# A change to a kernel

A Trainium2 kernel in raw Bass. Each change is traced through the code before it is run; then its result is given, and at the end why.

## The inputs

From the reference program:

~~~python
kernel_name = 'mk_adaln_d1_jaxref_r8_660649'
_drawn_inputs = setup_inputs
def setup_inputs(seed: int=0):
    np.random.seed(seed)
    _w = jnp.asarray
    def _L0_attn_setup():
        import jax, jax.numpy as jnp
        import numpy as np
        B, L, C = (4, 128, 128)
        H = 8
        D = C // H
        MAX_SAMPLES = 32
        HALF_S = MAX_SAMPLES // 2
        S = 2 * HALF_S + 1
        K = 64
        MAX_FREQ = 16.0
        MIN_FREQ = 1.0
        def _silu(v):
            return v * jax.nn.sigmoid(v)
        key = jax.random.key(seed)
        ks = jax.random.split(key, 6)
        x = jax.random.normal(ks[0], (B, L, C), dtype=jnp.float32)
        wave_w = jax.random.normal(ks[1], (2 * H, C), dtype=jnp.float32) * 0.02
        wave_b = jnp.zeros((2 * H,), dtype=jnp.float32)
        kernel_w = jax.random.normal(ks[2], (H * K, C), dtype=jnp.float32) * (0.1 / np.sqrt(C))
        kernel_b = jnp.zeros((H * K,), dtype=jnp.float32)
        out_w = jax.random.normal(ks[3], (C, C), dtype=jnp.float32) * (0.1 / np.sqrt(C))
        return {'x': x, 'wave_w': wave_w, 'wave_b': wave_b, 'kernel_w': kernel_w, 'kernel_b': kernel_b, 'out_w': out_w}
    _L0_attn_in = _L0_attn_setup()
    def _L0_ffn_setup():
        import jax, jax.numpy as jnp
        import numpy as np
        TOP_K = 2
        key = jax.random.key(seed)
        ks = jax.random.split(key, 5)
        B, S, H, E = (2, 128, 128, 8)
        return {'hidden_states': jax.random.normal(ks[0], (B, S, H), dtype=jnp.float32), 'router_w': jax.random.normal(ks[1], (E, H), dtype=jnp.float32) * 0.02, 'router_b': jax.random.normal(ks[2], (E,), dtype=jnp.float32) * 0.02, 'expert_w': jax.random.normal(ks[3], (E, H, H), dtype=jnp.float32) * 0.02, 'expert_b': jax.random.normal(ks[4], (E, H), dtype=jnp.float32) * 0.02}
    _L0_ffn_in = _L0_ffn_setup()
    _L0_c = _w((lambda *s: np.random.randn(*s).astype(np.float32) * 0.05)(16, 128))
    _L0_wmod = _w((lambda *s: np.random.randn(*s).astype(np.float32) * 0.05)(128, 6 * 128) * 128 ** (-0.5))
    _d = {'L0_attn_x': _L0_attn_in['x'], 'L0_attn_wave_w': _L0_attn_in['wave_w'], 'L0_attn_wave_b': _L0_attn_in['wave_b'], 'L0_attn_kernel_w': _L0_attn_in['kernel_w'], 'L0_attn_kernel_b': _L0_attn_in['kernel_b'], 'L0_attn_out_w': _L0_attn_in['out_w'], 'L0_ffn_router_w': _L0_ffn_in['router_w'], 'L0_ffn_router_b': _L0_ffn_in['router_b'], 'L0_ffn_expert_w': _L0_ffn_in['expert_w'], 'L0_ffn_expert_b': _L0_ffn_in['expert_b'], 'L0_c': _L0_c, 'L0_wmod': _L0_wmod}
    _x0 = _d['L0_attn_x']
    _d['L0_attn_x'] = jax.random.normal(jax.random.fold_in(jax.random.key(seed), 1), (16, 256, 128), dtype=_x0.dtype)
    del _x0
    return _d
def setup_inputs(seed=0):
    import zlib
    import numpy as np
    out = dict(_drawn_inputs(seed))
    spreads = {'L0_attn_wave_b': (0.0, 0.8), 'L0_attn_kernel_b': (0.0, 0.8)}
    factors = {'L0_attn_wave_w': 8.0,
     'L0_attn_kernel_w': 8.0,
     'L0_attn_out_w': 8.0,
     'L0_ffn_router_b': 2.758,
     'L0_ffn_expert_b': 8.0}
    for name, (base, spread) in spreads.items():
        noise = np.random.default_rng([zlib.crc32(name.encode()), seed]).standard_normal(out[name].shape)
        drawn = base * np.exp(spread * noise) if base else spread * noise
        out[name] = jnp.asarray(drawn.astype(out[name].dtype))
    for name, factor in factors.items():
        out[name] = (out[name] * factor).astype(out[name].dtype)
    return out
~~~

## The kernel

This version passes the check below. Parts that the changes do not touch are left out, as marked.

~~~python
from contextlib import ExitStack
import numpy as np
import concourse.bass as bass
from concourse import mybir
ALU = mybir.AluOpType
ACT = mybir.ActivationFunctionType
AX = mybir.AxisListType
F32 = mybir.dt.float32
BF16 = mybir.dt.bfloat16
I16 = mybir.dt.int16
P = 128
B, L, C = 16, 256, 128
LT = L // P
H, D = 8, 16
S, HALF = 33, 16
E = 8
EPS = 1e-5
NP = 3
NW = H * S
HG = 3
NG = -(-H // HG)
UNITS = ((0, 1),) + tuple((i, 2) for i in range(1, B - 1, 2)) + ((B - 1, 1),)
NU = len(UNITS)
BT = 2 * LT
BLK = 6
# ... lines 26 to 28 left out
NGRID = 50
WIDE = 64
ROWS = H + 1
RW = ROWS * S
MW = NB * BLK
END, FAR = 19, 10
# ... lines 35 to 37 left out
def constants():
# ... lines 39 to 46 left out
    pad = np.zeros(END - FAR, np.float32)
    ends = np.stack([np.concatenate([-s[:END], s[S - FAR:], pad]), np.concatenate([s[S - END:], -s[:FAR], pad])])
    sign = np.array([[-1.0, 1.0], [1.0, -1.0]], np.float32)
    edge = np.array([[1.0, 2.0 - L], [2.0 - L, 1.0]], np.float32)
    for name, v in (("ends", ends), ("sign", sign), ("edge", edge)):
        c[name] = np.broadcast_to(np.tile(v.reshape(LT, -1), (BT // LT, 1)).reshape(1, -1), (P, v.size * BT // LT)).astype(np.float32)
    c["lcol"] = (np.arange(P)[:, None] + P * (np.arange(BT)[None, :] % LT)).astype(np.float32)
    c["erow"] = np.broadcast_to(np.arange(NP * E, dtype=np.float32) % E, (P, NP * E)).copy()
    c["pmask"] = (np.arange(NP * E)[:, None] // E == np.arange(NP)[None, :]).astype(np.float32)
    bits = np.repeat(np.array([1 << k for k, _, _ in STAGES], np.int16), NGRID)
# ... lines 57 to 63 stand in the diff
    "experts": (NP * E, [("eb", C), ("pmask", NP)]),
}
def build(nc, t):
    ctx = ExitStack()
    with ctx:
# ... lines 69 to 72 left out
        def sem(name):
            return ctx.enter_context(nc.semaphore(name))
        packs, at = {}, {}
# ... lines 76 to 83 left out
        ident, xrow, off, lcol, erow = (at[n] for n in ("ident", "xrow", "off", "lcol", "erow"))
        ends = at["ends"].rearrange("p (a s) -> p a s", s=2 * END)
        sign, edge = (at[n].rearrange("p (a e) -> p a e", e=2) for n in ("sign", "edge"))
        jcol = at["jcol"].rearrange("p (a j) -> p a j", j=NGRID)
        owT, rwT, eb, pmask = (at[n] for n in ("owT", "rwT", "eb", "pmask"))
        weT = at["weT"].rearrange("p (e c) -> p e c", e=E)
        bits = sb("bits", [P, len(STAGES), NGRID], I16)
        proj = sb("proj", [P, RW])
        kbl = sb("kbl", [NP, RW]); kbr = sb("kbr", [NP, RW]); kbs = sb("kbs", [NP, NP, RW], BF16)
        kbt = sb("kbt", [NP, 2, RW], BF16); kbp = sb("kbp", [NP, RW], BF16)
        one = sb("one", [NP, P], BF16)
        rb = sb("rb", [P, E])
        ebr = sb("ebr", [NP * E, C]); ebs = sb("ebs", [NP * E, NP, C], BF16)
        ebt = sb("ebt", [NP * E, 2, C], BF16); ebp = sb("ebp", [NP * E, C], BF16)
# ... lines 98 to 100 left out
        wmod = sb("wmod", [P, 6 * C])
        modT = sb("modT", [P, 6, B])
# ... lines 103 to 128 left out
        h2T = sb("h2T", [P, BT * P]); h2L = sb("h2L", [P, L])
        lg = sb("lg", [P, BT, E]); top = sb("top", [P, BT, E]); topi = sb("topi", [P, BT, E], mybir.dt.uint32)
        hit = sb("hit", [P, BT, 2, NP * E]); mk = sb("mk", [P, BT, NP * E])
        mkT = sb("mkT", [NP * E, BT * P], BF16); mkL = sb("mkL", [NP * E, L], BF16)
        mkb = [sb(f"mkb{i}", [P, E, BT * P], BF16) for i in range(2)]
        hm = [sb(f"hm{i}", [P, E, L]) for i in range(2)]
        moeT = sb("moeT", [P, BT * P])
        scratch = nc.dram_tensor("mask_rows", (2, E, BT * P), BF16, kind="Internal").ap()
        pT = [bank("pT0"), bank("pT1")]
        pR = [bank("pR0"), bank("pR1")]
        pX = bank("pX")
# ... lines 140 to 146 stand in the diff
        d_out = sem("d_out")
        g_zero = sem("g_zero"); v_zero = sem("v_zero")
        v_kbp = sem("v_kbp"); v_ebp = sem("v_ebp"); v_modT = sem("v_modT"); v_gate = sem("v_gate")
        a_silc = sem("a_silc"); t_mod = sem("t_mod")
        v_bs1 = sem("v_bs1"); v_mv1 = sem("v_mv1"); v_sq1 = sem("v_sq1")
        g_ve1 = sem("g_ve1"); g_rs1 = sem("g_rs1"); a_xn1 = sem("a_xn1")
        a_mu2 = sem("a_mu2"); a_sq2 = sem("a_sq2"); g_ve2 = sem("g_ve2"); g_rs2 = sem("g_rs2"); a_xn2 = sem("a_xn2")
        g_nm1 = sem("g_nm1"); g_nm2 = sem("g_nm2")
        t_xT = sem("t_xT"); a_hT = sem("a_hT"); t_hb = sem("t_hb"); a_hs = sem("a_hs")
        t_row = sem("t_row"); a_row = sem("a_row"); a_th = sem("a_th")
        v_sum = sem("v_sum"); v_fp = sem("v_fp"); v_inv = sem("v_inv"); v_lin = sem("v_lin"); a_u = sem("a_u"); a_uR = sem("a_uR")
        v_eI = sem("v_eI"); v_sc = sem("v_sc"); v_sf = sem("v_sf"); v_near = sem("v_near")
        v_mask = sem("v_mask"); v_lps = sem("v_lps"); v_lpe = sem("v_lpe"); v_pe = sem("v_pe"); v_kap = sem("v_kap")
        a_abs = sem("a_abs"); a_c = sem("a_c"); v_prod = sem("v_prod")
        v_net = sem("v_net"); v_mult = sem("v_mult"); v_end = sem("v_end"); v_endw = sem("v_endw")
        t_A = sem("t_A"); a_A = sem("a_A"); t_ao = sem("t_ao"); a_ao = sem("a_ao"); t_y = sem("t_y"); a_y = sem("a_y")
        a_g = sem("a_g"); t_g = sem("t_g"); v_x2 = sem("v_x2")
        t_x2T = sem("t_x2T"); a_h2T = sem("a_h2T"); t_lg = sem("t_lg"); v_lg = sem("v_lg")
        v_top = sem("v_top"); v_topi = sem("v_topi"); v_hit = sem("v_hit"); v_mk = sem("v_mk")
        t_mk = sem("t_mk"); a_mk = sem("a_mk"); t_mb = sem("t_mb"); v_hm = sem("v_hm")
        t_moe = sem("t_moe"); a_moe = sem("a_moe"); t_out = sem("t_out"); v_out = sem("v_out")
        block = ctx.enter_context(nc.Block())
        N_ZERO = 6
        LAST = NU - 1
        LATE = NU - 2
        def spread(ap, shape, axis):
            return ap.unsqueeze(axis).to_broadcast(shape)
        def run(i, lag, stage, *args):
            if 0 <= i + lag < NU:
                stage(i + lag, *args)
        def second(i, lag, stage, *args):
            if 0 <= i + lag < NU and UNITS[i + lag][1] == 2:
                stage(i + lag, *args)
        def before(n):
            return UNITS[n][0] if n < NU else B
        def tiles(n):
            return LT * UNITS[n][1]
# ... lines 184 to 196 left out
        def late_image(n, b):
            return before(n) + b - before(LATE)
        def masked_before(img):
            return img + 3 * max(img - before(LATE), 0)
        def scale_of(k, n, b):
            return modT[:, k, before(n) + b:before(n) + b + 1]
        def start_of(n, bt, rows, s0, s1):
            c0 = SHIFT[bt % LT]
            return T[n % 2][:, bt, rows, c0 + s0:c0 + s1]
        @block.sync
        def _(sp):
# ... lines 208 to 220 stand in the diff
                    return
                w = tiles(n) * P
                sp.wait_ge(a_mk, n + 1)
                if n >= 2:
                    sp.wait_ge(d_mkb[n % 2], 16 * (n // 2))
                sp.dma_start(scratch[n % 2][:, 0:w], mkT[0:E, 0:w]).then_inc(d_mk, 16)
                sp.wait_ge(d_mk, 16 * (n + 1))
                if n >= 2:
                    sp.wait_ge(v_hm, before(n - 1))
                sp.dma_start(mkb[n % 2][:, :, 0:w], spread(scratch[n % 2][:, 0:w], [P, E, w], 0)).then_inc(d_mkb[n % 2], 16)
            def store(n):
                sp.wait_ge(v_out, n + 1)
                sp.dma_start(rows_of("out", n), of_x(n)).then_inc(d_out, 16)
# ... lines 234 to 236 left out
            sp.wait_ge(d_out, 16 * NU)
        @block.gpsimd
        def _(pool):
            nc.gpsimd.memset(mhalf[:, :], -0.5).then_inc(g_zero, 1)
            nc.gpsimd.memset(proj[:, NW + 2 * H:RW], 0.0).then_inc(g_zero, 1)
            nc.gpsimd.memset(kbl[:, NW + 2 * H:RW], 0.0).then_inc(g_zero, 1)
# ... lines 243 to 246 left out
            def rstd(n, sq, ve, done, rs, out, mu, nm, last):
                w = tiles(n)
                nc.gpsimd.tensor_scalar(ve[:, 0:w], sq[:, 0:w], 1.0 / C, EPS, ALU.mult, ALU.add).then_inc(done, 1)
                pool.wait_ge(done, n + 1)
# ... lines 251 to 262 left out
                rstd(n, sq2, ve2, g_ve2, rs2, g_rs2, mu2, nm2, g_nm2)
            for i in range(-2, NU + 2):
                run(i, 2, rstd1)
                run(i, -1, rstd2)
# ... lines 267 to 282 stand in the diff
                act.wait_ge(meant, count)
                for bt in range(w):
                    ins = nc.scalar.activation(junk[:, bt, :], of_x(n)[:, bt, :], ACT.Square, bias=mu[:, bt:bt + 1],
                                               accum_out=sq[:, bt:bt + 1])
                ins.then_inc(done, 1)
            def stats2(n):
# ... lines 289 to 293 left out
            def normal(n, ready, xn, rs, nm, done):
                act.wait_ge(ready, n + 1)
                for bt in range(tiles(n)):
                    ins = nc.scalar.activation(xn[:, bt, :], of_x(n)[:, bt, :], ACT.Identity,
                                               bias=nm[:, bt:bt + 1], scale=rs[:, bt:bt + 1])
                ins.then_inc(done, 1)
# ... lines 300 to 304 left out
            def norm2(n):
                normal(n, g_nm2, xn2, rs2, nm2, a_xn2)
            def front_hT(n):
                if n == 0:
                    act.wait_ge(v_modT, 2)
                act.wait_ge(t_xT, n + 1)
                if n > 0:
                    act.wait_ge(t_row, LT * before(n))
                    act.wait_ge(t_hb, n)
# ... lines 314 to 321 stand in the diff
                        act.wait_ge(g_zero, N_ZERO)
                    act.wait_ge(t_row, g + 1)
                    if n >= 2 and bt == 0:
                        act.wait_ge(v_mult, LT * before(n - 1))
                    nc.scalar.activation(start_of(n, bt, slice(0, ROWS), 0, S),
                                         pR[g % 2][:, 0:RW].rearrange("p (h s) -> p h s", s=S), ACT.Silu).then_inc(a_row, 1)
            def front_hs(n):
                w = tiles(n)
                act.wait_ge(t_hb, n + 1)
                if n >= 2:
                    act.wait_ge(t_ao, before(n - 1))
                dst = hs[n % 2][:, 0:w, :, :].rearrange("p t (j a) (q d) -> p (t j) (a q) d", a=2, q=2)[:, :, 0:4:3, :]
                nc.scalar.activation(dst, pX[:, 0:w * C].rearrange("p (x a d) -> p x a d", a=2, d=D), ACT.Copy).then_inc(a_hs, 1)
            def front_wave(n):
                act.wait_ge(a_row, LT * before(n + 1))
                if n > 0:
                    act.wait_ge(v_sum, n)
                for q in range(LT):
                    own = slice(q, tiles(n), LT)
                    wave = T[n % 2][:, own, H, SHIFT[q]:SHIFT[q] + 2 * H]
                    nc.scalar.activation(th[:, own, 0, :], wave[:, :, 0:H], ACT.Tanh, scale=0.5)
                    ins = nc.scalar.activation(th[:, own, 1, :], wave[:, :, H:2 * H], ACT.Tanh)
                ins.then_inc(a_th, 1)
            def front_u(n):
                if n == 0:
                    act.wait_ge(d_early, 16)
                act.wait_ge(v_lin, n + 1)
                for bt in range(tiles(n)):
                    ins = nc.scalar.activation(u[:, bt, :], xrow, ACT.Identity, bias=nlf[:, bt:bt + 1],
                                               scale=invf[:, bt:bt + 1])
                ins.then_inc(a_u, 1)
                act.wait_ge(a_u, n + 1)
# ... lines 354 to 369 stand in the diff
                if n > 0:
                    act.wait_ge(t_ao, before(n - 1) + min(b, UNITS[n - 1][1] - 1) + 1)
                for m in halves:
                    for j in range(H // 2):
                        k = 4 * m + j
                        act.wait_ge(t_A, 8 * img + k + 1)
                        nc.scalar.activation(A[b][:, m, 2 * j:2 * j + 2, :].rearrange("p h l -> p (h l)"), pT[k % 2][:, :],
                                             ACT.Copy).then_inc(a_A, 1)
            def mid_ao(n):
                w = tiles(n) * P
                act.wait_ge(t_ao, before(n + 1))
# ... lines 381 to 383 left out
            def mid_y(n):
                w = tiles(n) * P
# ... lines 386 to 389 left out
            def mid_gate(n):
                if n == 0:
                    act.wait_ge(v_gate, 3)
                act.wait_ge(a_y, n + 1)
                for b in range(UNITS[n][1]):
                    nc.scalar.activation(y[:, b * L:(b + 1) * L], y[:, b * L:(b + 1) * L], ACT.Copy,
# ... lines 396 to 401 stand in the diff
                for b in range(UNITS[n][1]):
                    nc.scalar.activation(h2T_of(n)[:, b * L:(b + 1) * L], pX[:, b * L:(b + 1) * L], ACT.Identity,
                                         bias=scale_of(3, n, b), scale=scale_of(4, n, b)).then_inc(a_h2T, 1)
            def back_mk(n):
                w = tiles(n) * P
                act.wait_ge(t_mk, n + 1)
                if 0 < n < LAST:
                    act.wait_ge(t_moe, before(n))
                    act.wait_ge(d_mk, 16 * n)
                nc.scalar.activation(mkT_of(n)[:, 0:w], pL[0:NP * E, 0:w], ACT.Copy).then_inc(a_mk, 1)
            def back_moe(n):
                if n > 0:
                    act.wait_ge(t_out, n)
                act.wait_ge(t_moe, before(n + 1))
                for b in range(UNITS[n][1]):
# ... lines 417 to 433 stand in the diff
                run(i, -2, back_moe)
# ... lines 435 to 464 stand in the diff
                dve.wait_ge(done, 2)
# ... lines 466 to 471 stand in the diff
                                               ALU.mult, ALU.add).then_inc(done, 1)
                dve.wait_ge(done, 6)
                nc.vector.scalar_tensor_tensor(out, parts[:, 2, :], of_part[:, 2:3], sums_[:, 1, :],
                                               ALU.mult, ALU.add).then_inc(done, 1)
            def start():
                nc.vector.memset(warm[:, :], 0.0).then_inc(v_zero, 1)
# ... lines 478 to 498 stand in the diff
                nc.vector.tensor_scalar(gaT[:, :, :], gaT[:, :, :], 0.25, None, ALU.max).then_inc(v_gate, 1)
                dve.wait_ge(v_gate, 2)
                nc.vector.scalar_tensor_tensor(gate, gsT[:, :, :], -1.0, gaT[:, :, :], ALU.add, ALU.mult).then_inc(v_gate, 1)
            def stats1(n):
                w = tiles(n)
                dve.wait_ge(d_x[n], 16)
                for bt in range(w):
                    ins = nc.vector.bn_stats(st1[:, bt, :], of_x(n)[:, bt, :])
                ins.then_inc(v_bs1, 1)
                dve.wait_ge(v_bs1, n + 1)
                for bt in range(w):
                    ins = nc.vector.bn_aggr(mv1[:, bt, :], st1[:, bt, :])
                ins.then_inc(v_mv1, 1)
                dve.wait_ge(v_mv1, n + 1)
                if n > 0:
                    dve.wait_ge(g_nm1, n)
                nc.vector.tensor_scalar(mu1[:, 0:w], mv1[:, 0:w, 0], -1.0, None, ALU.mult)
                nc.vector.tensor_scalar(sq1[:, 0:w], mv1[:, 0:w, 1], float(C), None, ALU.mult).then_inc(v_sq1, 1)
# ... lines 517 to 522 stand in the diff
                nc.vector.scalar_tensor_tensor(lp[:, 0:w], sums[:, 0:w, 1], PHASE / H, lcol[:, 0:w], ALU.mult,
                                               ALU.add).then_inc(v_fp, 1)
                dve.wait_ge(v_fp, n + 1)
                nc.vector.reciprocal(invf[:, 0:w], f[:, 0:w]).then_inc(v_inv, 1)
                dve.wait_ge(v_inv, n + 1)
                nc.vector.scalar_tensor_tensor(nlf[:, 0:w], lp[:, 0:w], -1.0, invf[:, 0:w], ALU.mult, ALU.mult).then_inc(v_lin, 1)
            def ends_of(n):
                w = tiles(n)
                nc.vector.tensor_tensor(lps[:, 0:w, :], spread(lp[:, 0:w], [P, w, 2], 2), sign[:, 0:w, :],
                                        ALU.mult).then_inc(v_lps, 1)
                nc.vector.tensor_tensor(fe[:, 0:w, :], spread(f[:, 0:w], [P, w, 2 * END], 2), ends[:, 0:w, :], ALU.mult)
                dve.wait_ge(v_lps, n + 1)
                nc.vector.tensor_tensor(lpe[:, 0:w, :], lps[:, 0:w, :], edge[:, 0:w, :], ALU.add).then_inc(v_lpe, 1)
                dve.wait_ge(v_lpe, n + 1)
                both = fe[:, 0:w, :].rearrange("p a (e s) -> p a e s", e=2)
                nc.vector.tensor_tensor(both, both,
                                        spread(lpe[:, 0:w, :], [P, w, 2, END], 3), ALU.add).then_inc(v_pe, 1)
                dve.wait_ge(v_pe, n + 1)
                nc.vector.tensor_scalar(kap[:, 0:w, :, :], both, 0.0, 1.0, ALU.max, ALU.min).then_inc(v_kap, 1)
            def grid(n):
# ... lines 543 to 547 left out
                nc.vector.scalar_tensor_tensor(eI[:, 0:w, :], uR[:, 0:w, :], ROUND, jcol[:, 0:w, :], ALU.subtract,
                                               ALU.add).then_inc(v_eI, 1)
                nc.vector.tensor_scalar(sc[:, 0:w, :], uR[:, 0:w, 0:NB], ROUND, -float(HALF), ALU.subtract, ALU.max).then_inc(v_sc, 1)
                dve.wait_ge(v_eI, n + 1)
                nc.vector.tensor_tensor(mask[:, :, 0:w, :], spread(eI[:, 0:w, :], [P, nk, w, NGRID], 1),
                                        spread(bits[:, :, :], [P, nk, w, NGRID], 2), ALU.bitwise_and).then_inc(v_mask, 1)
                dve.wait_ge(v_sc, n + 1)
                nc.vector.scalar_tensor_tensor(sf[:, 0:w, :], sc[:, 0:w, :], float(HALF), u[:, 0:w, 0:NB],
# ... lines 556 to 562 stand in the diff
                for k in stages:
                    bit, j0, j1 = STAGES[k]
                    if k == 0:
                        dve.wait_ge(v_mask, n + 1)
# ... lines 567 to 569 left out
                    w = tiles(n)
                    rows = T[n % 2][:, 0:w, 0:H, :]
# ... lines 572 to 574 left out
            def products(n):
                dve.wait_ge(v_kap, n + 1)
                dve.wait_ge(a_row, LT * before(n + 1))
                for q in range(LT):
                    own = slice(q, tiles(n), LT)
# ... lines 580 to 585 left out
            def sum_ends(n):
# ... lines 587 to 589 left out
                nc.vector.tensor_reduce(endw[:, 0:w, 1, :], prodF[:, 0:w, :, :], AX.X, ALU.add).then_inc(v_endw, 1)
            def spread_out(n, b):
# ... lines 592 to 595 left out
                if n > 0:
                    dve.wait_ge(t_A, 8 * (before(n - 1) + min(b, UNITS[n - 1][1] - 1) + 1))
                for bt in range(2 * b, 2 * b + 2):
                    nc.vector.tensor_tensor(
# ... lines 600 to 602 left out
                        ALU.mult).then_inc(v_mult, 1)
                dve.wait_ge(v_mult, LT * (img + 1))
# ... lines 605 to 609 left out
            def residual(n):
# ... lines 611 to 617 left out
            def route(n):
                w = tiles(n)
                if n == 0:
                    dve.wait_ge(d_late, 32)
                dve.wait_ge(t_lg, n + 1)
                nc.vector.tensor_tensor(lg[:, 0:w, :], pL[:, 0:w * E].rearrange("p (a e) -> p a e", e=E),
                                        spread(rb[:, :], [P, w, E], 1), ALU.add).then_inc(v_lg, 1)
# ... lines 625 to 633 left out
                nc.vector.tensor_tensor(hit[:, 0:w, :, :], spread(spread(erow, [P, 2, NP * E], 1), [P, w, 2, NP * E], 1),
                                        spread(topi[:, 0:w, 0:2], [P, w, 2, NP * E], 3), ALU.is_equal).then_inc(v_hit, 1)
# ... lines 636 to 638 left out
                nc.vector.tensor_tensor(mk[:, 0:w, :], hit[:, 0:w, 0, :], hit[:, 0:w, 1, :], ALU.add).then_inc(v_mk, 1)
            def masked(n, b):
                dve.wait_ge(a_h2T, before(n) + b + 1)
                if n > 0:
                    dve.wait_ge(t_moe, before(n - 1) + min(b, UNITS[n - 1][1] - 1) + 1)
                own = h2T_of(n)[:, b * L:(b + 1) * L]
                if n >= LATE:
                    for k in range(4):
                        dve.wait_ge(t_mb, 4 * late_image(n, b) + k + 1)
                        nc.vector.tensor_tensor(hm[b][:, 2 * k:2 * k + 2, :],
                                                mask_bank(k)[:, :].rearrange("p (e l) -> p e l", e=2),
                                                spread(own, [P, 2, L], 1), ALU.mult).then_inc(v_hm, 1)
                    return
                if b == 0:
                    dve.wait_ge(d_mkb[n % 2], 16 * (n // 2 + 1))
                nc.vector.tensor_tensor(hm[b][:, :, :], mkb[n % 2][:, :, b * L:(b + 1) * L],
                                        spread(own, [P, E, L], 1), ALU.mult).then_inc(v_hm, 1)
            def total(n):
                dve.wait_ge(t_out, n + 1)
                nc.vector.tensor_tensor(of_x(n), moe_bank(n)[:, 0:tiles(n) * C].rearrange("p (a c) -> p a c", c=C),
# ... lines 659 to 677 stand in the diff
                run(i, 0, spread_out, 0)
                run(i, 1, grid)
                run(i, -1, route)
                second(i, 0, spread_out, 1)
# ... lines 682 to 692 stand in the diff
            route(LATE)
            total(LATE - 1)
            masked(LATE, 0)
            route(LAST)
            masked(LATE, 1)
            masked(LAST, 0)
            total(LATE)
            total(LAST)
        @block.tensor
        def _(pe):
            mm = nc.tensor.matmul
            def warm_up(count):
                for _ in range(count):
                    mm(pE[:, :], warm[:, 0:P], warm[:, :], start=True, stop=True)
# ... lines 707 to 717 stand in the diff
                    pe.wait_ge(a_hs, n)
                if n > 2:
                    pe.wait_ge(a_h2T, before(n - 2))
# ... lines 721 to 731 stand in the diff
                        pe.wait_ge(a_row, g - 1)
                    dst = pR[g % 2][:, 0:RW]
                    mm(dst, one[:, :], kbp[:, :], start=True, stop=False)
                    pe.wait_ge(a_hT, before(n) + bt // 2 + 1)
                    if g == 0:
                        pe.wait_ge(d_proj, 48)
                        pe.wait_ge(g_zero, 2)
                    mm(dst, hT[:, bt * P:(bt + 1) * P], proj[:, :], start=False, stop=True).then_inc(t_row, 1)
            def front_hb(n):
                pe.wait_ge(a_hT, before(n + 1))
# ... lines 742 to 744 left out
            def mid_A(n, b, m):
                img = before(n) + b
                if m == 0:
                    pe.wait_ge(v_end, img + 1)
                for j in range(H // 2):
                    k = 4 * m + j
                    if 8 * img + k >= 2:
                        pe.wait_ge(a_A, 8 * img + k - 1)
                    for a in range(2):
                        for i in range(LT):
                            c0 = (2 * a + i) * P
                            ins = nc.tensor.transpose(pT[k % 2][:, c0:c0 + P],
                                                      AT[:, 2 * b + i, 2 * j + a, m * P:(m + 1) * P], ident)
                    ins.then_inc(t_A, 1)
# ... lines 759 to 772 left out
            def mid_y(n):
                w = tiles(n) * P
                if n == 0:
                    pe.wait_ge(d_late, 32)
                pe.wait_ge(a_ao, n + 1)
                mm(pY[:, 0:w], owT, aoT[:, 0:w], start=True, stop=True).then_inc(t_y, 1)
            def mid_gate(n):
                pe.wait_ge(a_g, before(n + 1))
                for bt in range(tiles(n)):
                    ins = nc.tensor.transpose(pY[:, bt * C:(bt + 1) * C], y[:, bt * P:(bt + 1) * P], ident)
                ins.then_inc(t_g, 1)
            def back_x2T(n):
                pe.wait_ge(a_xn2, n + 1)
                pe.wait_ge(a_hs, min(n + 3, NU))
                if n > 0:
                    pe.wait_ge(a_h2T, before(n))
                for bt in range(tiles(n)):
                    ins = nc.tensor.transpose(pX[:, bt * P:(bt + 1) * P], xn2[:, bt, :], ident)
                ins.then_inc(t_x2T, 1)
# ... lines 792 to 797 stand in the diff
                for bt in range(tiles(n)):
                    ins = mm(pL[:, bt * E:(bt + 1) * E], h2T_of(n)[:, bt * P:(bt + 1) * P], rwT, start=True, stop=True)
                ins.then_inc(t_lg, 1)
            def back_mk(n):
                pe.wait_ge(v_mk, n + 1)
                for bt in range(tiles(n)):
                    ins = nc.tensor.transpose(pL[0:NP * E, bt * P:(bt + 1) * P], mk[:, bt, :], ident)
                ins.then_inc(t_mk, 1)
            def back_mb(n, b):
                pe.wait_ge(a_mk, n + 1)
                q = late_image(n, b)
                for k in range(4):
                    if q > 0:
                        pe.wait_ge(v_hm, masked_before(before(n) + b - 1) + k + 1)
# ... lines 812 to 815 left out
            def back_experts(n, b):
                img = before(n) + b
                if n < LATE:
                    pe.wait_ge(v_hm, img + 1)
                if b == 0:
                    pe.wait_ge(a_mk, n + 1)
                    if n == 0:
                        pe.wait_ge(v_ebp, 8)
                    if n == LAST:
                        pe.wait_ge(v_x2, NU)
                    elif n > 0:
                        pe.wait_ge(v_out, n)
                dst = moe_bank(n)[:, b * L:(b + 1) * L]
                mm(dst, ebp[:, :], mkT_of(n)[:, b * L:(b + 1) * L], start=True, stop=False)
                for e in range(E):
                    if n >= LATE and e % 2 == 0:
                        pe.wait_ge(v_hm, masked_before(img) + e // 2 + 1)
                    ins = mm(dst, weT[:, e, :], hm[b][:, e, :], start=False, stop=(e == E - 1))
                ins.then_inc(t_moe, 1)
            def back_out(n):
                pe.wait_ge(a_moe, before(n + 1))
                for bt in range(tiles(n)):
# ... lines 838 to 858 stand in the diff
                run(i, 0, mid_A, 0, 1)
                run(i, -1, back_mk)
                run(i, 0, mid_attend, 0, 0)
                run(i, 0, mid_attend, 0, 1)
            mid_A(LATE, 1, 0)
            mid_A(LATE, 1, 1)
# ... lines 865 to 879 stand in the diff
            back_mk(LATE)
            back_mb(LATE, 0)
            back_x2T(LAST)
            back_logits(LAST)
            back_experts(LATE, 0)
            back_mb(LATE, 1)
            back_mk(LAST)
            back_experts(LATE, 1)
            back_mb(LAST, 0)
# ... lines 889 to 891 left out
def kernel(L0_attn_x, L0_attn_wave_w, L0_attn_wave_b, L0_attn_kernel_w, L0_attn_kernel_b, L0_attn_out_w,
# ... lines 893 to 905 left out
    for r0, r1 in ((0, 0), (32, H)):
# ... lines 907 to 912 left out
    arrays["eb"] = a(np.tile(np.asarray(L0_ffn_expert_b), (NP, 1)))
# ... lines 914 to 929 left out
~~~

## The check

Each version is built for the chip and then run in the instruction-level simulator with its race detector on. The run must end, and the outputs must be finite and agree with the reference within bounds. A version can fail by a data race, a semaphore race, a deadlock, NaN or inf, wrong values, a read of memory that it has not written, or a refusal by the build. The simulator fills memory that was never written with NaN and refuses most reads of bytes that still belong to an earlier tile.

## Change 1, to the kernel above

~~~diff
--- before.py
+++ after.py
@@ -57,7 +57,8 @@
     c["bits"] = np.broadcast_to(bits, (P, len(STAGES) * NGRID)).copy()
     return c
 PACKS = {
-    "early": (P, [("ident", P), ("xrow", NGRID), ("jcol", BT * NGRID), ("off", BLK), ("ends", BT * 2 * END),
+    "first": (P, [("ident", P)]),
+    "early": (P, [("xrow", NGRID), ("jcol", BT * NGRID), ("off", BLK), ("ends", BT * 2 * END),
                   ("sign", BT * 2), ("edge", BT * 2), ("lcol", BT)]),
     "proj": (P, [("kwl", NW), ("wvT", 40)]),
     "late": (P, [("erow", NP * E), ("owT", P), ("rwT", E), ("weT", E * P)]),
@@ -140,7 +141,7 @@
         pY = bank("pY")
         pE = bank("pE")
         pL = bank("pL")
-        d_c = sem("d_c"); d_wmod = sem("d_wmod"); d_early = sem("d_early"); d_late = sem("d_late"); d_kb = sem("d_kb")
+        d_c = sem("d_c"); d_wmod = [sem(f"d_wmod{i}") for i in range(2)]; d_first = sem("d_first"); d_early = sem("d_early"); d_late = sem("d_late"); d_kb = sem("d_kb")
         d_proj = sem("d_proj"); d_bits = sem("d_bits"); d_exp = sem("d_exp")
         d_x = [sem(f"d_x{i}") for i in range(NU)]
         d_mk = sem("d_mk"); d_mkb = [sem(f"d_mkb{i}") for i in range(2)]
@@ -208,13 +209,19 @@
             def load_x(n):
                 sp.dma_start(of_x(n), rows_of("x", n)).then_inc(d_x[n], 16)
             load_x(0)
+            sp.dma_start(packs["first"][:, :], t["first"]).then_inc(d_first, 16)
+            sp.dma_start(proj[:, 0:NW], t["proj"][:, 0:NW]).then_inc(d_proj, 16)
+            sp.dma_start(proj[:, NW:NW + H], t["proj"][:, NW:NW + H]).then_inc(d_proj, 16)
+            sp.dma_start(proj[:, NW + H:NW + 2 * H], t["proj"][:, NW + 32:NW + 40]).then_inc(d_proj, 16)
+            load_x(1)
             sp.dma_start(packs["early"][:, :], t["early"]).then_inc(d_early, 16)
             sp.dma_start(bits[:, :, :], t["bits"].rearrange("p (k j) -> p k j", j=NGRID)).then_inc(d_bits, 16)
-            load_x(1)
             sp.dma_start(packs["experts"][:, :], t["experts"]).then_inc(d_exp, 16)
+            sp.wait_ge(a_hT, 1)
+            load_x(2)
             sp.dma_start(packs["late"][:, :], t["late"]).then_inc(d_late, 16)
             sp.dma_start(rb[:, :], t["rb"].rearrange("(a e) -> a e", a=1).to_broadcast([P, E])).then_inc(d_late, 16)
-            for n in range(2, NU):
+            for n in range(3, NU):
                 load_x(n)
             def masks(n):
                 if n >= LATE:
@@ -267,16 +274,14 @@
         @block.scalar
         def _(act):
             act.dma_start(cT[:, :], t["cT"]).then_inc(d_c, 16)
-            act.dma_start(wmod[:, :], t["wmod"]).then_inc(d_wmod, 16)
+            act.dma_start(wmod[:, 0:2 * C], t["wmod"][:, 0:2 * C]).then_inc(d_wmod[0], 16)
             act.dma_start(kbl[:, 0:NW], t["kbl"].to_broadcast([NP, NW])).then_inc(d_kb, 16)
             wvb = t["wvb"].rearrange("r a -> a r")
             act.dma_start(kbl[:, NW:NW + H], wvb[:, 0:H].to_broadcast([NP, H])).then_inc(d_kb, 16)
             act.dma_start(kbl[:, NW + H:NW + 2 * H], wvb[:, 32:32 + H].to_broadcast([NP, H])).then_inc(d_kb, 16)
             act.wait_ge(d_c, 16)
             nc.scalar.activation(scT[:, :], cT[:, :], ACT.Silu).then_inc(a_silc, 1)
-            act.dma_start(proj[:, 0:NW], t["proj"][:, 0:NW]).then_inc(d_proj, 16)
-            act.dma_start(proj[:, NW:NW + H], t["proj"][:, NW:NW + H]).then_inc(d_proj, 16)
-            act.dma_start(proj[:, NW + H:NW + 2 * H], t["proj"][:, NW + 32:NW + 40]).then_inc(d_proj, 16)
+            act.dma_start(wmod[:, 2 * C:6 * C], t["wmod"][:, 2 * C:6 * C]).then_inc(d_wmod[1], 16)
             def squares(n, junk, total, mu, meant, count, sq, done):
                 w = tiles(n)
                 nc.scalar.activation(mu[:, 0:w], total[:, 0:w], ACT.Copy, scale=-1.0 / C).then_inc(meant, 1)
@@ -314,8 +319,8 @@
                 for b in range(UNITS[n][1]):
                     nc.scalar.activation(hT[:, b * L:(b + 1) * L], pX[:, b * L:(b + 1) * L], ACT.Identity,
                                          bias=scale_of(0, n, b), scale=scale_of(1, n, b)).then_inc(a_hT, 1)
-            def front_row(n, b):
-                for bt in range(LT * b, min(LT * (b + 1), tiles(n))):
+            def front_row(n, *own):
+                for bt in (q for q in own if q < tiles(n)):
                     g = LT * before(n) + bt
                     if g == 0:
                         act.wait_ge(v_zero, 1)
@@ -354,16 +359,18 @@
                 if n > 0:
                     act.wait_ge(v_sc, n)
                 nc.scalar.activation(uR[:, 0:tiles(n), :], u[:, 0:tiles(n), :], ACT.Copy, bias=ROUND).then_inc(a_uR, 1)
-            def front_c(n):
-                w = tiles(n)
-                act.wait_ge(v_near, n + 1)
-                if n > 0:
-                    act.wait_ge(v_mult, LT * before(n))
+            def front_c(n, r0, r1):
+                w = tiles(n)
+                if r0 == 0:
+                    act.wait_ge(v_near, n + 1)
+                    if n > 0:
+                        act.wait_ge(v_mult, LT * before(n))
                 cells = c[:, 0:w, :].rearrange("p a (j r) -> p a j r", r=BLK)
-                for r in range(BLK):
-                    ins = nc.scalar.activation(cells[:, :, :, r], near[:, 0:w, :], ACT.Abs, bias=off[:, r:r + 1])
-                ins.then_inc(a_abs, 1)
-                act.wait_ge(a_abs, n + 1)
+                for r in range(r0, r1):
+                    nc.scalar.activation(cells[:, :, :, r], near[:, 0:w, :], ACT.Abs, bias=off[:, r:r + 1]).then_inc(a_abs, 1)
+            def front_fall(n):
+                w = tiles(n)
+                act.wait_ge(a_abs, BLK * (n + 1))
                 nc.scalar.activation(c[:, 0:w, :], c[:, 0:w, :], ACT.Relu, bias=1.0, scale=-1.0).then_inc(a_c, 1)
             def mid_A(n, b, halves=(0, 1)):
                 img = before(n) + b
@@ -396,6 +403,8 @@
                                          scale=scale_of(2, n, b)).then_inc(a_g, 1)
             def back_h2T(n):
                 act.wait_ge(t_x2T, n + 1)
+                if n == 0:
+                    act.wait_ge(v_modT, 4)
                 if n > 0 and n != LAST:
                     act.wait_ge(v_hm, before(n))
                     act.wait_ge(t_lg, n)
@@ -417,17 +426,23 @@
                     nc.scalar.activation(moeT[:, b * L:(b + 1) * L], moe_bank(n)[:, b * L:(b + 1) * L], ACT.Copy,
                                          scale=scale_of(5, n, b)).then_inc(a_moe, 1)
             for i in range(-2, LAST):
+                second(i, -1, mid_A, 1)
                 run(i, 1, front_hT)
-                second(i, -1, mid_A, 1)
+                run(i, 0, front_c, 0, 1)
                 run(i, -1, mid_ao)
+                run(i, 0, front_c, 1, 2)
+                run(i, 1, front_row, 0)
+                run(i, 0, front_c, 2, 3)
                 run(i, -1, mid_y)
                 run(i, -1, mid_gate)
-                run(i, 1, front_row, 0)
                 run(i, 1, front_row, 1)
+                run(i, 0, front_c, 3, BLK)
+                run(i, 1, front_row, 2)
+                run(i, 0, front_fall)
+                run(i, 1, front_row, 3)
                 run(i, 1, front_wave)
+                run(i, -1, stats2)
                 run(i, 1, front_hs)
-                run(i, 0, front_c)
-                run(i, -1, stats2)
                 run(i, -1, norm2)
                 run(i, 1, front_u)
                 run(i, -1, back_h2T)
@@ -435,30 +450,30 @@
                 run(i, 0, mid_A, 0)
                 run(i, -1, back_mk)
                 run(i, 2, norm1)
-            mid_A(LATE, 1, (0,))
-            front_c(LAST)
-            mid_A(LATE, 1, (1,))
+            mid_A(LATE, 1)
+            front_c(LAST, 0, BLK)
             mid_ao(LATE)
+            front_fall(LAST)
             mid_y(LATE)
             mid_gate(LATE)
             mid_A(LAST, 0)
             stats2(LATE)
             mid_ao(LAST)
-            norm2(LATE)
             mid_y(LAST)
             mid_gate(LAST)
+            norm2(LATE)
             back_h2T(LATE)
             back_moe(LATE - 1)
             stats2(LAST)
+            norm2(LAST)
             back_mk(LATE)
-            norm2(LAST)
             back_h2T(LAST)
             back_mk(LAST)
             back_moe(LATE)
             back_moe(LAST)
         @block.vector
         def _(dve):
-            def parts_on_partitions(x_, rest, parts, sums_, out, of_part, done):
+            def parts_of(x_, rest, parts, done):
                 nc.vector.tensor_copy(parts[:, 0, :], x_).then_inc(done, 1)
                 dve.wait_ge(done, 1)
                 nc.vector.tensor_tensor(rest, x_, parts[:, 0, :], ALU.subtract).then_inc(done, 1)
@@ -466,6 +481,8 @@
                 nc.vector.tensor_copy(parts[:, 1, :], rest).then_inc(done, 1)
                 dve.wait_ge(done, 3)
                 nc.vector.tensor_tensor(parts[:, 2, :], rest, parts[:, 1, :], ALU.subtract).then_inc(done, 1)
+            def on_partitions(parts, sums_, out, of_part, done):
+                dve.wait_ge(done, 4)
                 nc.vector.tensor_scalar(sums_[:, 0, :], parts[:, 0, :], of_part[:, 0:1], None, ALU.mult).then_inc(done, 1)
                 dve.wait_ge(done, 5)
                 nc.vector.scalar_tensor_tensor(sums_[:, 1, :], parts[:, 1, :], of_part[:, 1:2], sums_[:, 0, :],
@@ -478,21 +495,28 @@
                 nc.vector.memset(one[:, :], 1.0).then_inc(v_zero, 1)
                 nc.vector.memset(T[0][:, :, :, :], 0.0).then_inc(v_zero, 1)
             def projection_parts():
-                dve.wait_ge(d_early, 16)
                 dve.wait_ge(d_kb, 48)
                 dve.wait_ge(g_zero, 3)
-                parts_on_partitions(kbl[:, :], kbr[:, :], kbs, kbt, kbp[:, :], ident[0:NP, 0:NP], v_kbp)
+                parts_of(kbl[:, :], kbr[:, :], kbs, v_kbp)
+            def projection_rows():
+                dve.wait_ge(d_first, 16)
+                on_partitions(kbs, kbt, kbp[:, :], ident[0:NP, 0:NP], v_kbp)
             def expert_parts():
                 dve.wait_ge(d_exp, 16)
-                parts_on_partitions(eb, ebr[:, :], ebs, ebt, ebp[:, :], pmask, v_ebp)
+                parts_of(eb, ebr[:, :], ebs, v_ebp)
+                on_partitions(ebs, ebt, ebp[:, :], pmask, v_ebp)
+            def selectors():
                 nc.vector.tensor_copy(sel[:, :, :], spread(ident[0:NP * E, 0:E], [NP * E, E, P], 2)).then_inc(v_ebp, 1)
-            def modulation():
-                dve.wait_ge(t_mod, 1)
-                nc.vector.tensor_copy(modT[:, :, :].rearrange("p k b -> p (k b)"), pR[0][:, 0:6 * B]).then_inc(v_modT, 1)
-                dve.wait_ge(v_modT, 1)
-                nc.vector.tensor_scalar(modT[:, 1:5:3, :], modT[:, 1:5:3, :], 1.0, None, ALU.add).then_inc(v_modT, 1)
+            def modulation(part):
+                ks = slice(0, 2) if part == 0 else slice(2, 6)
+                dve.wait_ge(t_mod, part + 1)
+                nc.vector.tensor_copy(modT[:, ks, :].rearrange("p k b -> p (k b)"),
+                                      pL[:, ks.start * B:ks.stop * B]).then_inc(v_modT, 1)
+                dve.wait_ge(v_modT, 2 * part + 1)
+                nc.vector.tensor_scalar(modT[:, 3 * part + 1, :], modT[:, 3 * part + 1, :], 1.0, None, ALU.add).then_inc(v_modT, 1)
             def gates():
                 gate = modT[:, 2:6:3, :]
+                dve.wait_ge(v_modT, 3)
                 nc.vector.tensor_scalar(gsT[:, :, :], gate, 0.0, 2.0, ALU.is_ge, ALU.mult)
                 nc.vector.scalar_tensor_tensor(gaT[:, :, :], gate, -1.0, gate, ALU.mult, ALU.max).then_inc(v_gate, 1)
                 dve.wait_ge(v_gate, 1)
@@ -517,6 +541,8 @@
             def line(n):
                 w = tiles(n)
                 dve.wait_ge(a_th, n + 1)
+                if n == 0:
+                    dve.wait_ge(d_early, 16)
                 nc.vector.tensor_reduce(sums[:, 0:w, :], th[:, 0:w, :, :], AX.X, ALU.add).then_inc(v_sum, 1)
                 dve.wait_ge(v_sum, n + 1)
                 nc.vector.tensor_scalar(f[:, 0:w], sums[:, 0:w, 0], FREQ_T / H, FREQ_MID, ALU.mult, ALU.add)
@@ -556,7 +582,7 @@
                                                ALU.min, ALU.subtract).then_inc(v_sf, 1)
                 dve.wait_ge(v_sf, n + 1)
                 if n > 0:
-                    dve.wait_ge(a_abs, n)
+                    dve.wait_ge(a_abs, BLK * n)
                 nc.vector.tensor_tensor(near[:, 0:w, :], sf[:, 0:w, :], spread(f[:, 0:w], [P, w, NB], 2),
                                         ALU.mult).then_inc(v_near, 1)
             def network(n, stages):
@@ -659,19 +685,21 @@
                                         of_x(n),
                                         ALU.add).then_inc(v_out, 1)
             start()
-            for i in range(-2, LAST):
+            stats1(0)
+            projection_parts()
+            modulation(0)
+            projection_rows()
+            for i in range(-1, LAST):
                 run(i, 0, network, range(0, 2))
                 run(i, 2, stats1)
-                if i == -2:
-                    projection_parts()
-                    modulation()
-                    gates()
+                if i == -1:
+                    expert_parts()
                 run(i, 0, sum_ends)
                 run(i, 0, network, range(2, 4))
                 run(i, -2, masked, 0)
                 run(i, 0, network, range(4, 5))
+                run(i, -1, residual)
                 second(i, -2, masked, 1)
-                run(i, -1, residual)
                 run(i, 0, network, range(5, 6))
                 run(i, 1, line)
                 run(i, 1, ends_of)
@@ -682,11 +710,13 @@
                 run(i, 1, products)
                 run(i, -2, total)
                 if i == 0:
-                    expert_parts()
+                    modulation(1)
+                    gates()
+                    selectors()
             network(LAST, range(0, 6))
             sum_ends(LAST)
+            masked(LATE - 1, 0)
             spread_out(LAST, 0)
-            masked(LATE - 1, 0)
             residual(LATE)
             masked(LATE - 1, 1)
             residual(LAST)
@@ -707,11 +737,13 @@
             pe.wait_ge(v_zero, 1)
             warm_up(9)
             pe.wait_ge(a_silc, 1)
-            pe.wait_ge(d_wmod, 16)
-            for k in range(6):
-                ins = mm(pR[0][:, k * B:(k + 1) * B], wmod[:, k * C:(k + 1) * C], scT[:, :], start=True, stop=True)
-            ins.then_inc(t_mod, 1)
-            pe.wait_ge(d_early, 16)
+            def modulation(part, ks):
+                pe.wait_ge(d_wmod[part], 16)
+                for k in ks:
+                    ins = mm(pL[:, k * B:(k + 1) * B], wmod[:, k * C:(k + 1) * C], scT[:, :], start=True, stop=True)
+                ins.then_inc(t_mod, 1)
+            modulation(0, range(0, 2))
+            pe.wait_ge(d_first, 16)
             def front_xT(n):
                 pe.wait_ge(a_xn1, n + 1)
                 if n > 0:
@@ -721,11 +753,10 @@
                 for bt in range(tiles(n)):
                     ins = nc.tensor.transpose(pX[:, bt * P:(bt + 1) * P], xn1[:, bt, :], ident)
                 ins.then_inc(t_xT, 1)
-            def front_row(n, b):
-                for bt in range(LT * b, min(LT * (b + 1), tiles(n))):
+            def front_row(n, *own):
+                for bt in (q for q in own if q < tiles(n)):
                     g = LT * before(n) + bt
                     if g == 0:
-                        pe.wait_ge(v_modT, 1)
                         pe.wait_ge(v_kbp, 7)
                         pe.wait_ge(v_zero, 2)
                     if g >= 2:
@@ -792,6 +823,7 @@
             def back_logits(n):
                 if n == 0:
                     pe.wait_ge(d_late, 32)
+                    pe.wait_ge(v_modT, 3)
                 pe.wait_ge(a_h2T, before(n + 1))
                 if n > 0:
                     pe.wait_ge(a_mk, n)
@@ -838,21 +870,24 @@
                     ins = nc.tensor.transpose(moe_bank(n)[:, bt * P:(bt + 1) * P], moeT[:, bt * P:(bt + 1) * P], ident)
                 ins.then_inc(t_out, 1)
             for i in range(-2, LAST):
+                second(i, -1, mid_A, 1, 0)
                 run(i, 1, front_xT)
-                second(i, -1, mid_A, 1, 0)
                 second(i, -1, mid_A, 1, 1)
                 second(i, -1, mid_attend, 1, 0)
                 second(i, -1, mid_attend, 1, 1)
+                run(i, 1, front_row, 0)
                 run(i, -1, mid_y)
-                run(i, 1, front_row, 0)
+                run(i, 1, front_row, 1)
                 run(i, -1, mid_gate)
-                run(i, 1, front_row, 1)
+                run(i, 1, front_row, 2, 3)
+                if i == -1:
+                    modulation(1, range(2, 6))
                 run(i, 1, front_hb)
                 if i == -1:
                     warm_up(9)
                 run(i, -2, back_experts, 0)
+                second(i, -2, back_experts, 1)
                 run(i, -1, back_x2T)
-                second(i, -2, back_experts, 1)
                 run(i, -1, back_logits)
                 run(i, 0, mid_A, 0, 0)
                 run(i, -2, back_out)
@@ -865,15 +900,15 @@
             mid_attend(LATE, 1, 0)
             mid_attend(LATE, 1, 1)
             mid_y(LATE)
+            back_experts(LATE - 1, 0)
             mid_gate(LATE)
             mid_A(LAST, 0, 0)
             mid_A(LAST, 0, 1)
             mid_attend(LAST, 0, 0)
             mid_attend(LAST, 0, 1)
-            back_experts(LATE - 1, 0)
             mid_y(LAST)
+            back_experts(LATE - 1, 1)
             back_x2T(LATE)
-            back_experts(LATE - 1, 1)
             mid_gate(LAST)
             back_logits(LATE)
             back_out(LATE - 1)
~~~

### Trace

1. Hunks in order.
   - `PACKS`: `ident` moves into a new pack "first".
   - Semaphores: `d_wmod` becomes two, `d_first` is added.
   - SP: loads "first", takes over the three `proj` loads, and places `load_x(2)` and later loads behind `a_hT` >= 1.
   - ACT start: `wmod` is loaded in two parts.
   - `front_row` takes tile indices. `front_c` is split into ranges of `r` plus `front_fall`, and `a_abs` counts 6 a unit.
   - `back_h2T` gains a `v_modT` 4 wait. The ACT loop and tail are reordered.
   - DVE: `parts_of` / `on_partitions` / `selectors` are split, `modulation(part)` reads `pL`, `gates` waits `v_modT` 3, `line` waits `d_early`, and `near` waits `BLK * n`. The loop starts at -1 and its order changes.
   - PE: modulation is in two parts into `pL`, the `v_modT` wait leaves `front_row`, `back_logits` gains one, and loop and tail are reordered.

2. Who writes `ident` before it is read? SP fills "first" with `d_first`. PE waits `d_first` 16 before any transpose. DVE reads it in `projection_rows` after its own `d_first` wait, and in `selectors` later on the same queue. The packing code is left out and is not in the diff.

3. Who covers the rest of "early" on DVE, now that `projection_parts` lost its wait? `lcol`, `ends`, `sign`, `edge` and `jcol` are read from `line(0)` onward, and `line` waits `d_early` 16 first. ACT reads `xrow` in `front_u(0)` after its wait, and `off` in `front_c(0)`, one iteration later on the same queue.

4. `v_kbp` by hand: `parts_of` gives 1, 2, 3, 4. `on_partitions` waits 4, then gives 5, waits 5, gives 6, waits 6, gives 7. PE waits 7. For `v_ebp`, the same seven plus the `selectors` copy make 8, which is what `back_experts(0)` waits for. `kbl` is covered by `d_kb` 48 and `g_zero` 3. `pmask` and `eb` stand behind `d_exp` 16, which SP issues before it waits for `a_hT`.

5. Modulation counts: part 0 copies k=0..1 (`pL` columns 0:32), `v_modT` 1, then adds 1 to row 1, giving 2. Part 1 waits `t_mod` 2, copies k=2..5 (columns 32:96), giving 3, waits 3, and adds 1 to row 3*1+1 = 4, giving 4. The old slice `1:5:3` was rows 1 and 4, so the values agree. `front_hT(0)` needs rows 0 and 1 and waits 2. `back_h2T(0)` needs rows 3 and 4 and waits 4. `gates` works on rows 2 and 5, complete at 3, and touches no byte of the pending add on row 4.

6. Does PE write `pL` for part 1 while DVE reads part 0 in that bank? The Trainium skill's PSUM page makes any such overlap a collision, whatever the columns. PE runs part 1 after `front_row(0, ...)`, whose second matmul waits `a_hT` 1. That follows ACT's `v_modT` 2, so the first copy has ended. The next `pL` writer is `back_logits(0)`, behind the new `v_modT` 3. The start flags of part 1 clear bits, not data, and every product there is a single matmul.

7. `pR[0]` no longer carries modulation, so dropping `v_modT` from PE `front_row` frees nothing that is still read. ACT writes `T[0]` at g=0: `t_row` 1 still implies `v_kbp` 7, issued by DVE after the `T[0]` memset.

8. Is `wmod` ready? PE part 0 waits `d_wmod[0]` for columns 0:256. Part 1 waits `d_wmod[1]` for 256:768. The loads are disjoint and each has its own semaphore. `d_proj` is waited at its full total of 48. Tile and semaphore growth are small.

9. SP now waits `a_hT` 1 before `load_x(2)`. `a_hT` 1 needs x(0), "first", `wmod` part 0, `cT` and, through DVE's queue ahead of `modulation(0)`, the `kbl` loads, all issued before it or on ACT. `stats1(2)` runs at DVE i=0, while `front_hT(0)` needs only DVE's `modulation(0)`. No cycle.

10. DVE loop from -1: the old i=-2 turn ran only `stats1(0)` among the printed lags plus the setup, and `stats1(0)`, `projection_parts`, `modulation(0)` and `projection_rows` now stand before the loop. `modulation(1)` at DVE i=0 needs PE part 1 from PE i=-1. Its first users on ACT, `mid_gate(0)` and `back_h2T(0)`, are at ACT i=1. `products(1)`, ahead of it, needs only front work of unit 1, at ACT i=0.

11. `front_c` counts: unit 0 gives `a_abs` 6, unit 1 gives 12, unit 8 gives 54. `front_fall(n)` waits 6(n+1). `near` of unit n waits 6n, so all six readers of unit n-1 are done. The piece with `r0 == 0` carries `v_near` and `v_mult`; the later pieces follow on the same queue. The split covers 0, 1, 2, 3..5 exactly.

12. Rows: a two-image unit has tiles 0..3. PE runs 0, `mid_y`, 1, `mid_gate`, 2, 3. ACT runs 0, `mid_y`, `mid_gate`, 1, 2, 3. Row 2 on PE waits until row 0 is drained, and row 3 until row 1. ACT's `mid_gate` feeds `a_g` before it drains row 1, and PE's `mid_gate` needs only `a_g`. A one-image unit skips 2 and 3 on both sides.

13. Mid loop, i=4: ACT starts with `mid_A(3,1)`, needing `t_A` from PE's two halves with `front_xT(5)` between. That transpose needs `a_xn1` 6, `a_hs` 5 and `a_h2T` of older units, all from earlier ACT turns. PE `back_experts(2,1)` before `back_x2T(3)` needs `masked(2,1)`, behind `residual(3)`, which needs `t_g` from PE's earlier `mid_gate(3)`. `back_x2T(3)` needs `a_hs` 6, from `front_hs(5)`, ahead of `norm2(3)`. It closes.

14. Tail, LATE=7, LAST=8: PE `back_experts(6,0)` before `mid_gate(7)` needs `masked(6,0)`, now before `spread_out(8,0)` and `residual(7)` on DVE, so no circle through `t_g`. `back_experts(6,1)` needs `masked(6,1)` after `residual(7)`, with PE `mid_gate(7)` already issued. `norm2(7)` after ACT `mid_gate(8)` needs `t_y` 9, which PE issues before `back_x2T(7)`. `norm2(8)` overwrites `xn2` after ACT's `back_h2T(7)` waited `t_x2T` 8, and `stats2(8)` follows `norm2(7)`, so `mu2` is safe.

15. The definitions of `moe_bank` and `mid_attend` are left out. The printed waits (`v_out` n, and `v_x2` NU only for LAST) move with `back_experts`, and nothing printed puts unit 6 in a bank the moved calls use.

16. Forecast: no printed line shows a fault. The riskiest new access is PE's second modulation into `pL` while DVE might still read the first. The `v_modT` 2 → `a_hT` 1 → `front_row(0)` chain closes it, and `v_modT` 3 in `back_logits` closes the other side. A pass is expected.

Verdict before the run: it passes the check (chance of passing: 86 in 100).

### Result

The version passed the check.

## Why change 1 passed

A near version failed with a data race:

~~~text
RaceCondition: Single-core race (core 0)
READ(early) without proper synchronization with prior op WRITE(early) that updates d_early to 16, but this READ only waited on d_early >= 0. The prior op is SDMA packets on HWDGE queue of SP (qSPDynamicHW) engines 0,1,2,3,4,5,6,7,8,9,10,11,12,13,14,15 (#6 on engine 0).
Prior Instruction I-58 :  SP DMACopy out=[dt.float32@early_set:[[428, 128], [1, 428]]] in=[dt.float32@in_early_set:[[428, 128], [1, 428]]] queue=qSPDynamicHW mode=Copy oob_is_err=True cce_op=AluOpType.bypass single_packet=False ant_dge_precooked=True  update:S[d_early]+=16
[cut]
~~~

From that version to this one:

~~~diff
--- before.py
+++ after.py
@@ -542,4 +542,6 @@
                 w = tiles(n)
                 dve.wait_ge(a_th, n + 1)
+                if n == 0:
+                    dve.wait_ge(d_early, 16)
                 nc.vector.tensor_reduce(sums[:, 0:w, :], th[:, 0:w, :, :], AX.X, ALU.add).then_inc(v_sum, 1)
                 dve.wait_ge(v_sum, n + 1)
~~~

The easiest place to break was the wait on the "early" pack. Before the change, `projection_parts` held `dve.wait_ge(d_early, 16)`, needed there for `ident`. That wait also covered every later DVE read of `lcol`, `ends`, `sign`, `edge` and `jcol`. The change moves `ident` into "first", and the wait becomes `d_first`, which proves nothing about "early". The new `if n == 0: dve.wait_ge(d_early, 16)` in `line` stands before the first DVE read of the pack, `lcol` in the `lp` instruction, and later reads follow on that queue. ACT has its own wait in `front_u`.

The near version lacks just those two lines. Its message reports a READ(early) that "only waited on d_early >= 0" against SP's load of 428 columns (50+200+6+152+8+8+4). The reader is likely `lcol` in `line(0)`; the printed part does not name it. ACT's wait cannot help: in ACT's queue `front_u(0)` stands after `front_wave(0)`, whose `a_th` is what `line(0)` waits for, so that count does not carry ACT's `d_early` wait.

The deciding rule is in the message and the skill's DMA page: only the full completion count, seen by or passed on to the reader, shows that the data has landed.

The other risk, PE's second modulation into `pL`, is ordered by `v_modT` 2, then `a_hT` 1, then `front_row(0)`.

The trace in hindsight. The forecast was right. Step 3 decided it: it names the wait that `projection_parts` lost and closes the gap with `line`'s `d_early` 16, exactly what the near version lacks. Step 6 closes the other new hazard, the shared `pL` bank, in the code. Step 2 relied on packing code that is left out, and step 15 on the unprinted `moe_bank` and `mid_attend`. Step 7 leaned on DVE issue order for the `T[0]` memset. The pass settles these for the simulator's checks only; nothing was run on a chip.

To carry over. When a packed load is split and a wait follows one member to a new semaphore, list every remaining member's first read on each engine, and find a wait on the old semaphore ahead of it.
